# GCN layers: unrolled product pipeline on TensorE, split product and weighting semaphores, early activation-table switches, later wait on the stores

A Trainium2 kernel in raw Bass, reviewed for correctness before it was run.

## The reference

~~~python
import numpy as np
import jax
import jax.numpy as jnp
def _softmax(x, axis=-1):
    return jax.nn.softmax(x, axis=axis)
def _gelu(x):
    return jax.nn.gelu(x, approximate=True)
def _silu(x):
    return jax.nn.silu(x)
def _sigmoid(x):
    return jax.nn.sigmoid(x)
def _layernorm(x, axis=-1, eps=1e-05):
    m = jnp.mean(x, axis=axis, keepdims=True)
    v = jnp.var(x, axis=axis, keepdims=True)
    return (x - m) / jnp.sqrt(v + eps)
def _scatter_add(tgt, idx, src, axis=0):
    return tgt.at[idx].add(src)
def _segment_sum(src, seg, n):
    return jax.ops.segment_sum(src, seg, n)
kernel_name = 'mk_gnn_preln_d2_gnn_r32_a7c874'
def setup_inputs(seed: int=0):
    np.random.seed(seed)
    _w = jnp.asarray
    def _rec_inputs():
        import jax
        import jax.numpy as jnp
        _gk = jax.random.key(seed)
        x = -0.0003713 + 1 * jax.random.normal(jax.random.fold_in(_gk, 1), (3125, 128), jnp.float32)
        _s = jax.random.randint(jax.random.fold_in(_gk, 2), (50000,), 0, 3125, jnp.int32)
        _d = jax.random.randint(jax.random.fold_in(_gk, 3), (50000,), 0, 3125, jnp.int32)
        _loop = jnp.arange(3125, dtype=jnp.int32)
        src = jnp.concatenate([_s, _d, _loop])
        dst = jnp.concatenate([_d, _s, _loop])
        _o = jnp.argsort(dst, stable=True)
        src = src[_o]
        dst = dst[_o]
        edge_type_16 = jax.random.randint(jax.random.fold_in(_gk, 12), (103125,), 0, 16, jnp.int32)
        return (x, src, dst, edge_type_16)
    x, src, dst, edge_type_16 = _rec_inputs()
    def _L0_gnn_setup():
        import jax, jax.numpy as jnp
        import numpy as np
        N, E = (3125, 50000)
        IN_DIM, HID, OUT_DIM = (128, 256, 128)
        LN_EPS = 1e-05
        def _gcn_norm(edge_index, n_nodes):
            loops = jnp.arange(n_nodes, dtype=edge_index.dtype)
            src = jnp.concatenate([edge_index[0], loops])
            dst = jnp.concatenate([edge_index[1], loops])
            deg = jax.ops.segment_sum(jnp.ones_like(dst, dtype=jnp.float32), dst, num_segments=n_nodes)
            dinv = jnp.where(deg > 0, jax.lax.rsqrt(deg), 0.0)
            norm = dinv[src] * dinv[dst]
            return (src, dst, norm)
        def _gcn_conv(x, W, b, src, dst, norm, n_nodes):
            h = x @ W
            msg = h[src] * norm[:, None]
            out = jax.ops.segment_sum(msg, dst, num_segments=n_nodes)
            return out + b
        def _layernorm(x, g, b):
            mu = jnp.mean(x, axis=-1, keepdims=True)
            var = jnp.mean(jnp.square(x - mu), axis=-1, keepdims=True)
            return (x - mu) * jax.lax.rsqrt(var + LN_EPS) * g + b
        key = jax.random.key(seed)
        ks = jax.random.split(key, 16)
        inp = {'x': jax.random.normal(ks[0], (N, IN_DIM), dtype=jnp.float32), 'edge_index': jax.random.randint(ks[1], (2, E), 0, N, dtype=jnp.int32), 'W0': jax.random.normal(ks[2], (IN_DIM, HID), dtype=jnp.float32) * 0.05, 'b0': jnp.zeros((HID,), dtype=jnp.float32), 'W1': jax.random.normal(ks[3], (HID, HID), dtype=jnp.float32) * 0.05, 'b1': jnp.zeros((HID,), dtype=jnp.float32), 'W2': jax.random.normal(ks[4], (HID, HID), dtype=jnp.float32) * 0.05, 'b2': jnp.zeros((HID,), dtype=jnp.float32), 'W3': jax.random.normal(ks[5], (HID, OUT_DIM), dtype=jnp.float32) * 0.05, 'b3': jnp.zeros((OUT_DIM,), dtype=jnp.float32), 'a0': jnp.ones((1,), dtype=jnp.float32), 'a1': jnp.ones((1,), dtype=jnp.float32), 'a2': jnp.ones((1,), dtype=jnp.float32), 'g0': jnp.ones((HID,), dtype=jnp.float32), 'beta0': jnp.zeros((HID,), dtype=jnp.float32), 'g1': jnp.ones((HID,), dtype=jnp.float32), 'beta1': jnp.zeros((HID,), dtype=jnp.float32), 'g2': jnp.ones((HID,), dtype=jnp.float32), 'beta2': jnp.zeros((HID,), dtype=jnp.float32)}
        return inp
    _L0_gnn_all = _L0_gnn_setup()
    _L0_gnn_in = {k: v for k, v in _L0_gnn_all.items() if k in ('W0', 'b0', 'W1', 'b1', 'W2', 'b2', 'W3', 'b3', 'a0', 'a1', 'a2', 'g0', 'beta0', 'g1', 'beta1', 'g2', 'beta2')}
    del _L0_gnn_all
    def _L1_gnn_setup():
        import jax, jax.numpy as jnp
        import numpy as np
        NUM_NODES = 50000
        NUM_RELATIONS = 16
        HIDDEN = 128
        NUM_LAYERS = 3
        NUM_EDGES = 50000
        def _fast_rgcn_layer(x, src, tgt, edge_type, W_r, root_r, bias_r):
            N, d = x.shape
            R = W_r.shape[0]
            seg = tgt * R + edge_type
            msg = x[src]
            agg = jax.ops.segment_sum(msg, seg, num_segments=N * R).reshape(N, R, d)
            cnt = jax.ops.segment_sum(jnp.ones_like(edge_type, dtype=x.dtype), seg, num_segments=N * R).reshape(N, R, 1)
            agg = agg / jnp.clip(cnt, 1.0, None)
            out = jnp.einsum('nrd,rdo->no', agg, W_r)
            out = out + x @ root_r + bias_r
            return out
        key = jax.random.key(seed)
        ks = jax.random.split(key, 6)
        edge_index = jax.random.randint(ks[0], (2, NUM_EDGES), 0, NUM_NODES, dtype=jnp.int64)
        edge_type = jax.random.randint(ks[1], (NUM_EDGES,), 0, NUM_RELATIONS, dtype=jnp.int64)
        scale = 1.0 / np.sqrt(HIDDEN)
        node_init = jax.random.normal(ks[2], (NUM_NODES, HIDDEN), dtype=jnp.float32) * scale
        W = jax.random.normal(ks[3], (NUM_LAYERS, NUM_RELATIONS, HIDDEN, HIDDEN), dtype=jnp.float32) * scale
        root = jax.random.normal(ks[4], (NUM_LAYERS, HIDDEN, HIDDEN), dtype=jnp.float32) * scale
        bias = jnp.zeros((NUM_LAYERS, HIDDEN), dtype=jnp.float32)
        return {'edge_index': edge_index, 'edge_type': edge_type, 'node_init': node_init, 'W': W, 'root': root, 'bias': bias}
    _L1_gnn_all = _L1_gnn_setup()
    _L1_gnn_in = {k: v for k, v in _L1_gnn_all.items() if k in ('W', 'root', 'bias')}
    del _L1_gnn_all
    return {'x': x, 'src': src, 'dst': dst, 'edge_type_16': edge_type_16, 'L0_gnn_W0': _L0_gnn_in['W0'], 'L0_gnn_b0': _L0_gnn_in['b0'], 'L0_gnn_W1': _L0_gnn_in['W1'], 'L0_gnn_b1': _L0_gnn_in['b1'], 'L0_gnn_W2': _L0_gnn_in['W2'], 'L0_gnn_b2': _L0_gnn_in['b2'], 'L0_gnn_W3': _L0_gnn_in['W3'], 'L0_gnn_b3': _L0_gnn_in['b3'], 'L0_gnn_a0': _L0_gnn_in['a0'], 'L0_gnn_a1': _L0_gnn_in['a1'], 'L0_gnn_a2': _L0_gnn_in['a2'], 'L0_gnn_g0': _L0_gnn_in['g0'], 'L0_gnn_beta0': _L0_gnn_in['beta0'], 'L0_gnn_g1': _L0_gnn_in['g1'], 'L0_gnn_beta1': _L0_gnn_in['beta1'], 'L0_gnn_g2': _L0_gnn_in['g2'], 'L0_gnn_beta2': _L0_gnn_in['beta2'], 'L1_gnn_W': _L1_gnn_in['W'], 'L1_gnn_root': _L1_gnn_in['root'], 'L1_gnn_bias': _L1_gnn_in['bias']}
def reference(x, src, dst, edge_type_16, L0_gnn_W0, L0_gnn_b0, L0_gnn_W1, L0_gnn_b1, L0_gnn_W2, L0_gnn_b2, L0_gnn_W3, L0_gnn_b3, L0_gnn_a0, L0_gnn_a1, L0_gnn_a2, L0_gnn_g0, L0_gnn_beta0, L0_gnn_g1, L0_gnn_beta1, L0_gnn_g2, L0_gnn_beta2, L1_gnn_W, L1_gnn_root, L1_gnn_bias):
    import jax
    import jax.numpy as jnp
    def _L0_gnn_ref(x, edge_index, W0, b0, W1, b1, W2, b2, W3, b3, a0, a1, a2, g0, beta0, g1, beta1, g2, beta2):
        import jax, jax.numpy as jnp
        import numpy as np
        N, E = (3125, 50000)
        IN_DIM, HID, OUT_DIM = (128, 256, 128)
        LN_EPS = 1e-05
        def _gcn_norm(edge_index, n_nodes):
            loops = jnp.arange(n_nodes, dtype=edge_index.dtype)
            src = jnp.concatenate([edge_index[0], loops])
            dst = jnp.concatenate([edge_index[1], loops])
            deg = jax.ops.segment_sum(jnp.ones_like(dst, dtype=jnp.float32), dst, num_segments=n_nodes)
            dinv = jnp.where(deg > 0, jax.lax.rsqrt(deg), 0.0)
            norm = dinv[src] * dinv[dst]
            return (src, dst, norm)
        def _gcn_conv(x, W, b, src, dst, norm, n_nodes):
            h = x @ W
            msg = h[src] * norm[:, None]
            out = jax.ops.segment_sum(msg, dst, num_segments=n_nodes)
            return out + b
        def _layernorm(x, g, b):
            mu = jnp.mean(x, axis=-1, keepdims=True)
            var = jnp.mean(jnp.square(x - mu), axis=-1, keepdims=True)
            return (x - mu) * jax.lax.rsqrt(var + LN_EPS) * g + b
        n_nodes = x.shape[0]
        src, dst, norm = _gcn_norm(edge_index, n_nodes)
        layers = [(W0, b0, a0, g0, beta0), (W1, b1, a1, g1, beta1), (W2, b2, a2, g2, beta2)]
        h = x
        for W, b, a, g, beta in layers:
            c = _gcn_conv(h, W, b, src, dst, norm, n_nodes)
            c = c * jax.nn.sigmoid(a)
            c = _layernorm(c, g, beta)
            h = jax.nn.elu(c)
        return _gcn_conv(h, W3, b3, src, dst, norm, n_nodes)
    def _L1_gnn_ref(edge_index, edge_type, node_init, W, root, bias):
        import jax, jax.numpy as jnp
        import numpy as np
        NUM_NODES = 50000
        NUM_RELATIONS = 16
        HIDDEN = 128
        NUM_LAYERS = 3
        NUM_EDGES = 50000
        def _fast_rgcn_layer(x, src, tgt, edge_type, W_r, root_r, bias_r):
            N, d = x.shape
            R = W_r.shape[0]
            seg = tgt * R + edge_type
            msg = x[src]
            agg = jax.ops.segment_sum(msg, seg, num_segments=N * R).reshape(N, R, d)
            cnt = jax.ops.segment_sum(jnp.ones_like(edge_type, dtype=x.dtype), seg, num_segments=N * R).reshape(N, R, 1)
            agg = agg / jnp.clip(cnt, 1.0, None)
            out = jnp.einsum('nrd,rdo->no', agg, W_r)
            out = out + x @ root_r + bias_r
            return out
        src, tgt = (edge_index[0], edge_index[1])
        x = node_init
        for i in range(NUM_LAYERS):
            x = _fast_rgcn_layer(x, src, tgt, edge_type, W[i], root[i], bias[i])
            if i < NUM_LAYERS - 1:
                x = jax.nn.relu(x)
        return x
    edge_index = jnp.stack([src, dst])
    h = jnp.maximum(_layernorm(x, axis=-1), 0.0)
    x = x + _L0_gnn_ref(h, edge_index, L0_gnn_W0, L0_gnn_b0, L0_gnn_W1, L0_gnn_b1, L0_gnn_W2, L0_gnn_b2, L0_gnn_W3, L0_gnn_b3, L0_gnn_a0, L0_gnn_a1, L0_gnn_a2, L0_gnn_g0, L0_gnn_beta0, L0_gnn_g1, L0_gnn_beta1, L0_gnn_g2, L0_gnn_beta2)
    h = jnp.maximum(_layernorm(x, axis=-1), 0.0)
    x = x + _L1_gnn_ref(edge_index, edge_type_16, h, L1_gnn_W, L1_gnn_root, L1_gnn_bias)
    return x
_drawn_inputs = setup_inputs
def setup_inputs(seed=0):
    import zlib
    import numpy as np
    out = dict(_drawn_inputs(seed))
    spreads = {'L0_gnn_b0': (0.0, 0.1),
     'L0_gnn_b1': (0.0, 0.1),
     'L0_gnn_b2': (0.0, 0.1),
     'L0_gnn_b3': (0.0, 0.1),
     'L0_gnn_g0': (1.0, 0.2),
     'L0_gnn_beta0': (0.0, 0.1),
     'L0_gnn_g1': (1.0, 0.2),
     'L0_gnn_beta1': (0.0, 0.1),
     'L0_gnn_g2': (1.0, 0.2),
     'L0_gnn_beta2': (0.0, 0.1),
     'L1_gnn_bias': (0.0, 0.1)}
    factors = {}
    for name, (base, spread) in spreads.items():
        noise = np.random.default_rng([zlib.crc32(name.encode()), seed]).standard_normal(out[name].shape)
        drawn = base * np.exp(spread * noise) if base else spread * noise
        out[name] = jnp.asarray(drawn.astype(out[name].dtype))
    for name, factor in factors.items():
        out[name] = (out[name] * factor).astype(out[name].dtype)
    return out
~~~

## The kernel before

This version passed the check below.

Parts that the change does not touch are left out, as marked.

~~~python
import numpy as np
import concourse.bass as bass
from concourse import mybir
from contextlib import ExitStack
F32, F16, I32 = mybir.dt.float32, mybir.dt.float16, mybir.dt.int32
ALU = mybir.AluOpType
ACT = mybir.ActivationFunctionType
AX = mybir.AxisListType
P = 128
NODES, EDGES = 3125, 103125
BLOCKS = -(-NODES // P)
NPAD = BLOCKS * P
WIN = 20
TILES = -(-EDGES // P)
GT = 4
TPAD = 816
GPAD = TPAD // GT
CHUNK = 48
EDGE_TILES = 808
LAST = EDGES - (TILES - 1) * P
IN_F, HID, REL, RF = 128, 256, 16, 128
F16_TOP = 60000.0
SCALE = 16.0
PAIR_SCALE0 = 1024.0
PAIR_TOP = 30000.0
EPS = 1e-5
PAIRS = EDGE_TILES // GT // 2
SLOT_TILES = 7
SLOTS = SLOT_TILES * P
CAP = 32
SPARE_AT, LAST_AT = 24 * CAP, 25 * CAP
PIECES = 3
SPARE_PAD = 1
ACROSS = 17
SPREAD = [(q, q * ACROSS, min(PAIRS, (q + 1) * ACROSS)) for q in range(-(-PAIRS // ACROSS))]
TAIL_AT = 4630
KEY_AT = 400
# ... lines 38 to 56 left out
class Prog:
    def __init__(self, nc, ctx, dram):
        self.nc, self.ctx, self.d = nc, ctx, dram
        def sb(name, shape, dt):
            return ctx.enter_context(nc.sbuf_tensor(name, shape, dt))
# ... lines 62 to 72 left out
        self.psum = ctx.enter_context(nc.psum_tensor("psum", [P, 8, 512], F32))
        self.n_sem, self.live = 0, []
        self.at = 0
    def sem(self, name):
        self.n_sem += 1
        handle = self.nc.alloc_semaphore(f"{name}_{self.n_sem}")
# ... lines 79 to 94 left out
class Bodies:
# ... lines 96 to 103 left out
    def vector(self, f):
        self.of["vector"] = f
    def tensor(self, f):
        self.of["tensor"] = f
def run(p, fast, general=None):
    def body(name):
        def both(e):
            f = fast.of.get(name)
# ... lines 112 to 129 left out
class Serial:
    def __init__(self, p, steps, iterations):
        self.steps, self.iterations = steps, iterations
        self.done, self.dma, self.passed = p.sem("steps"), p.sem("gathered"), p.sem("passed")
    def body(self, e, me):
        if me == "vector":
            e.sem_inc(self.done)
        per = len(self.steps)
        with e.Fori(0, self.iterations) as i:
            for n, (engine, step) in enumerate(self.steps):
# ... lines 140 to 147 left out
                else:
                    ins.then_inc(self.done, 1)
        e.wait_ge(self.done, self.iterations * per + 1)
def held(eng, sem, value, passed):
    eng.wait_ge(sem, value)
    eng.sem_inc(passed)
def bcast(ap, parts, at, n):
    return ap.rearrange("p (n o) -> p n o", o=1).to_broadcast([parts, n, at])
def prepare(p, t):
# ... lines 157 to 226 left out
    def _(e):
        e.wait_ge(s_ld, 13 * 16)
        e.wait_ge(s_sq, 1)
        e.activation(t.sig[:, 0:3], t.sig[:, 0:3], ACT.Exp, scale=-1.0).then_inc(s_sq, 1)
    @block.tensor
    def _(e):
# ... lines 233 to 235 left out
GW, NW = 400, NPAD // 400
# ... lines 237 to 322 left out
def root_of_degree(e, t, s_dg, s_sq):
    e.wait_ge(s_dg, 2)
    e.activation(t.degr, t.deg, ACT.Sqrt).then_inc(s_sq, 1)
def sum_degrees(e, p, t, s_dg):
    for b in range(BLOCKS):
        m = e.matmul(p.psum[:, 7, b:b + 1], t.cnt[:, b * P:(b + 1) * P], t.ones[0:32, 0:1], start=True, stop=True)
    m.then_inc(s_dg, 1)
def count_relations(p, t):
    nc = p.nc
    G = CHUNK // GT
    ROUNDS = TPAD // CHUNK
# ... lines 334 to 337 left out
    def _(e):
# ... lines 339 to 347 left out
        def adds(r, par):
            e.load(regs, t.gbase[0:1, bass.ds(r * G, G)])
            e.wait_ge(s_mm, r + 3)
            for g in range(G):
                base = e.snap(regs[g], min_val=0, max_val=NODES - 1)
# ... lines 353 to 377 left out
    def _(e):
        e.sem_inc(s_mm, 2)
        def count(r, par):
            e.wait_ge(s_cp, r * 2 + 2)
            e.wait_ge(s_ad, r * G + G)
            for k in range(CHUNK):
                g = k // GT
                m = e.matmul(p.psum[0:32, par, g * WIN:(g + 1) * WIN], t.now_r[par][:, k * 32:(k + 1) * 32],
                             t.now_c[par][:, k * WIN:(k + 1) * WIN], start=(k % GT == 0), stop=(k % GT == GT - 1))
            m.then_inc(s_mm, 1)
        with e.Fori(0, ROUNDS // 2) as i:
            for par in range(2):
# ... lines 390 to 392 left out
def window_weights(p, t):
    nc, d = p.nc, p.d
    NG = EDGE_TILES // GT
    LOAD = 8
# ... lines 397 to 446 left out
ZEROED = 16
def zero_adjacency(e, p, b0, b1):
    return e.memset(p.arena[:, b0 * NPAD:b1 * NPAD].bitcast(F32), 0.0)
def first_norm(p, t, fast):
    nc, d = p.nc, p.d
    s_ld, s_v, s_sq, s_st = p.sem("x"), p.sem("norm"), p.sem("roots"), p.sem("stored")
# ... lines 453 to 461 left out
    def _(e):
        e.dma_start(t.x[:, 0:BLOCKS - 1, :], d["x"][0:whole, :].rearrange("(b p) f -> p b f", p=P)).then_inc(s_ld, 16)
        e.wait_ge(s_v, 1)
        e.dma_start(t.x[0:NODES - whole, BLOCKS - 1, :], d["x"][whole:NODES, :]).then_inc(s_ld, 16)
        e.wait_ge(s_sq, 3)
# ... lines 467 to 471 left out
    def _(e):
# ... lines 473 to 481 left out
        for b in range(BLOCKS):
            v.inc(e.tensor_scalar(t.y[:, b, :], t.x[:, b, :], t.mv[:, b, 0:1], t.rstd[:, b:b + 1],
                                  ALU.subtract, ALU.mult))
        e.wait_ge(s_v, v.n)
        v.link(e, e.tensor_scalar(t.h0[:, :, 0, :], t.y, 0.0, None, ALU.max))
        v.link(e, e.scalar_tensor_tensor(t.h0[:, :, 1, :], t.y, 0.0, t.h0[:, :, 0, :], ALU.max, ALU.subtract))
        e.sem_inc(s_sq)
    @block.scalar
    def _(e):
        e.wait_ge(s_sq, 1)
        e.activation(t.rstd, t.var, ACT.Sqrt).then_inc(s_sq, 1)
    return block
def norm_memory(p):
# ... lines 495 to 503 left out
AT = 8
ASCAL = 7
NKEY = AT + AT - ASCAL
# ... lines 507 to 533 left out
def build_adjacency(p, t):
    G = AT // GT
    ROUNDS = EDGE_TILES // AT
    WIDE = BLOCKS * WIN
# ... lines 538 to 560 left out
    def _(e):
# ... lines 562 to 573 left out
        def keys(r, par):
# ... lines 575 to 577 left out
            e.wait_ge(s_st, r + 2)
            e.wait_ge(s_mm, r * G + 1)
            for k in range(AT):
                e.tensor_scalar(t.oh_k[par][:, k, :], t.iota_h[:, 0:WIDE], t.stage[:, par, 1, k:k + 1], None,
# ... lines 582 to 602 left out
        def adds(r, par, before):
            for g in range(G):
                base = e.snap(regs[par * G + g], min_val=0, max_val=NODES - 1)
                e.wait_ge(s_ct, r * G + g + 2 * G + 1)
                at = adj[:, :, bass.ds(base, WIN)]
                e.tensor_tensor(at, t.counts[par * G + g].rearrange("p (b w) -> p b w", b=BLOCKS), at, ALU.add).then_inc(s_ad, 1)
                e.wait_ge(s_ad, before + g + 1)
# ... lines 610 to 612 left out
        keys(1, 1)
        with e.Fori(0, (ROUNDS - 3) // 2) as i:
            for par in range(2):
                r = i * 2 + par
# ... lines 617 to 635 left out
    def _(e):
        e.sem_inc(s_ct, 2 * G)
        e.sem_inc(s_src, 2)
        def sources(r, par):
            held(e, s_st, r + 2, passed)
            held(e, s_src, r + 2, passed)
            for k in range(ASCAL):
                e.activation(t.away[:, k, :], t.iota_h[:, 0:P], ACT.Abs, bias=t.stage[:, par, 0, k:k + 1],
                             scale=-1.0).then_inc(s_df, 1)
            held(e, s_mm, r * G + 1, passed)
            held(e, s_df, r * ASCAL + ASCAL, passed)
            e.activation(t.oh_s[par][:, 0:ASCAL, :], t.away, ACT.Relu, bias=p.small[:, 3:4],
                         scale=-1.0).then_inc(s_src, 1)
        def take(r, par):
            for g in range(G):
                held(e, s_mm, r * G + g + G + 2, passed)
                held(e, s_ad, r * G + g + BLOCKS + 2 - 2 * G, passed)
                e.activation(t.counts[par * G + g], p.psum[:, 2 * par + g, 0:WIDE], ACT.Copy).then_inc(s_ct, 1)
        def take_placed(r, par):
            held(e, s_gm, r + 2, passed)
            held(e, s_km, r + 1, passed)
            held(e, s_cv, r + 1, passed)
            e.activation(t.valued[:, 0:512], p.psum[:, 4 + 2 * par, :], ACT.Copy).then_inc(s_gv, 1)
            e.activation(t.valued[:, 512:SLOTS], p.psum[:, 5 + 2 * par, 0:SLOTS - 512], ACT.Copy).then_inc(s_gv, 1)
        sources(0, 0)
        sources(1, 1)
        with e.Fori(0, (ROUNDS - 3) // 2) as i:
            for par in range(2):
                r = i * 2 + par
# ... lines 665 to 667 left out
        for r in range(ROUNDS - 3, ROUNDS):
            take(r, r % 2)
            take_placed(r, r % 2)
            if r + 2 < ROUNDS:
                sources(r + 2, r % 2)
    @block.tensor
    def _(e):
        e.sem_inc(s_mm, G + 1)
        e.sem_inc(s_gm)
        e.sem_inc(s_km)
        def turn(r, par):
            for g in range(G):
                upto = (g + 1) * GT
                e.wait_ge(s_src, r + 3)
                e.wait_ge(s_key, r * NKEY + upto + max(0, upto - ASCAL) + 1)
                e.wait_ge(s_ct, r * G + g + 1)
                for k in range(g * GT, g * GT + GT):
                    m = e.matmul(p.psum[:, 2 * par + g, 0:WIDE], t.oh_s[par][:, k, :], t.oh_k[par][:, k, :],
                                 start=(k % GT == 0), stop=(k % GT == GT - 1))
                m.then_inc(s_mm, 1)
        def place(r, par):
            e.wait_ge(s_slot, r * GT + GT)
            e.wait_ge(s_sk, r + 1)
            for c0, c1, bank in ((0, 512, 4 + 2 * par), (512, SLOTS, 5 + 2 * par)):
                for k in range(GT):
                    m = e.matmul(p.psum[:, bank, 0:c1 - c0], t.oh_s[par][:, GT + k, :], t.oh_slot[k][:, c0:c1],
                                 start=(k == 0), stop=(k == GT - 1))
            m.then_inc(s_gm, 1)
# ... lines 696 to 709 left out
        place(0, 0)
        with e.Fori(0, ROUNDS // 2) as i:
            for par in range(2):
                r = i * 2 + par
# ... lines 714 to 718 left out
GB = 5
GROUPS = BLOCKS // GB
GN = GB * P
def general_gcn_memory(p):
# ... lines 723 to 725 left out
    c = p.carve(26000)
    t.sums = c(2 * NPAD).rearrange("p (k n) -> p k n", k=2)
    t.gen_idx, t.gen_to, t.gen_nodes = c(TPAD + BLOCKS, I32), c(TPAD + BLOCKS), c(BLOCKS, I32)
    t.gen_oh, t.gen_iota, t.gen_dst, t.gen_starts = c(GW), c(GW), c(NW), c(NW)
    t.pick, t.halves, t.row = c(1, I32), c(HID, F16), c(HID)
    return t
def general_aggregate(p, t, l, kh):
# ... lines 733 to 740 left out
    for k in range(NW):
        steps.append(one_hot_of_dst(t, k))
        for f in range(kh):
            at = t.sums[:, f, k * GW:(k + 1) * GW]
            steps += [("tensor", lambda e, i, f=f: e.matmul(p.psum[:, 0, 0:GW], t.row[:, f * P:(f + 1) * P], t.gen_oh,
                                                            start=True, stop=True)),
                      ("vector", lambda e, i, at=at: e.tensor_tensor(at, at, p.psum[:, 0, 0:GW], ALU.add))]
    return Serial(p, steps, TPAD + BLOCKS)
def load_input(e, p, l, q):
    f = 2 * (RF if l == 0 else HID)
    h = p.h16[:, :, :, :].rearrange("p b h f -> p (b h f)")[:, 0:BLOCKS * f].rearrange("p (b f) -> p b f", b=BLOCKS)
    return e.dma_start(h[:, q * GB:q * GB + GB],
                       p.d[f"h16_{l}"][q * GN:q * GN + GN].rearrange("(b p) h f -> p b (h f)", p=P))
def gcn_layers(p, fast):
    done, layers = None, []
    for l in range(4):
        layer, done = gcn_layer(p, l, fast, done)
        layers.append(layer)
    block = Bodies()
    for name in layers[0].of:
        def body(e, name=name):
            for layer in layers:
                layer.of[name](e)
        block.of[name] = body
    return block
def gcn_layer(p, l, fast, before):
    nc, d = p.nc, p.d
    last = l == 3
    fin, fout = (RF if l == 0 else HID), (RF if last else HID)
    KH = fin // P
    h = p.h16[:, :, :, :].rearrange("p b h f -> p (b h f)")[:, 0:BLOCKS * 2 * fin].rearrange(
        "p (b h f) -> p b h f", b=BLOCKS, h=2)
    adj = p.arena[:, :].rearrange("p (b n) -> p b n", b=BLOCKS)
    work = p.work[:, :]
    zt = work[:, 0:2 * GN].rearrange("p (k n) -> p k n", k=2)
    u = work[:, 2 * GN:2 * GN + GB * fout].rearrange("p (b f) -> p b f", b=GB)
    ex = work[:, 4 * GN:4 * GN + GB * fout].rearrange("p (b f) -> p b f", b=GB)
    ho = work[:, 6 * GN:8 * GN].bitcast(F16).rearrange("p (b h f) -> p b h f", b=GB, h=2)
    xg = work[:, 6 * GN:7 * GN].rearrange("p (b f) -> p b f", b=GB)
    pair = work[:, 7 * GN:8 * GN].bitcast(F16).rearrange("p (b h f) -> p b h f", b=GB, h=2)
    STORES = 3 if last else 1
    brow, gain, shift = (p.rows[:, k, 0:fout] for k in range(3))
    over = [r.rearrange("p (o f) -> p o f", o=1).to_broadcast([P, GB, fout]) for r in (gain, shift)]
    ln = p.lnbuf
    stats = ln[:, 0:6 * GB].rearrange("p (b s) -> p b s", b=GB)
    mv = ln[:, 30:40].rearrange("p (b s) -> p b s", b=GB)
    var, rstd, tmp, cs, ds = ln[:, 40:45], ln[:, 45:50], ln[:, 50:55], ln[:, 55:60], ln[:, 60:65]
    csig = p.csig[:, :]
    bank = p.psum[:, :, :].rearrange("p a b -> p (a b)")
    s_w, s_mm, s_v, s_a, s_vq, s_st, s_x = (p.sem(n) for n in (
        "weights", "products", "node_ops", "scalar_ops", "asked", "stored", "x"))
    s_next = [p.sem("next_inputs") for _ in range(GROUPS - 1)]
    s_in = (before.inputs if before else [p.sem("inputs") for _ in range(GROUPS - 1)]) + [p.sem("last_input")]
    passed = p.sem("passed")
    NM, NA = KH + 1, KH + (1 if last else 2)
    loop = t = None
    if not fast:
        t = general_gcn_memory(p)
        loop, s_go = general_aggregate(p, t, l, KH), p.sem("constants")
    block = Bodies()
    @block.sync
    def _(e):
        if before is None:
            for q in range(GROUPS - 1):
                load_input(e, p, l, q).then_inc(s_in[q], 16)
        else:
            e.wait_ge(*before.products)
        e.dma_start(p.wts[:, 0:KH, 0:fout], d[f"W{l}"].rearrange("(k p) o -> p k o", p=P)).then_inc(s_w, 16)
        e.dma_start(brow, d[f"b{l}"].partition_broadcast(P)).then_inc(s_w, 16)
        if not last:
            e.dma_start(gain, d[f"g{l}"].partition_broadcast(P)).then_inc(s_w, 16)
            e.dma_start(shift, d[f"beta{l}"].partition_broadcast(P)).then_inc(s_w, 16)
        with e.Fori(0, GROUPS) as i:
            rows = bass.ds(i * GN, GN)
            if last:
                e.wait_ge(s_st, i * (16 * STORES) + 16)
                e.dma_start(xg, d["x_pad"][rows, :].rearrange("(b p) f -> p b f", p=P)).then_inc(s_x, 16)
                e.wait_ge(s_vq, i * 4 + 3)
                e.dma_start(d["x1"][rows, :].rearrange("(b p) f -> p b f", p=P), u).then_inc(s_st, 16)
                e.wait_ge(s_vq, i * 4 + 5)
                e.dma_start(d["rows_0"][rows, :].rearrange("(b p) f -> p b f", p=P), ex).then_inc(s_st, 16)
                e.dma_start(d["pair_0"][rows].rearrange("(b p) h f -> p b (h f)", p=P),
                            pair.rearrange("p b h f -> p b (h f)")).then_inc(s_st, 16)
            else:
                e.wait_ge(s_vq, i * 4 + 5)
                e.dma_start(d[f"h16_{l + 1}"][rows].rearrange("(b p) h f -> p b (h f)", p=P),
                            ho.rearrange("p b h f -> p b (h f)")).then_inc(s_st, 16)
        e.wait_ge(s_st, 16 + GROUPS * 16 * STORES)
    @block.gpsimd
    def _(e):
        if before:
            e.wait_ge(*before.stores)
        load_input(e, p, l, GROUPS - 1).then_inc(s_in[-1], 16)
        e.sem_inc(s_st, 16)
        e.wait_ge(s_in[-1], 16)
        if not fast:
            big = dict(allow_small_or_imprecise_dtypes=True)
            e.iota(t.gen_iota, [[1, GW]], base=0, channel_multiplier=0, **big).then_inc(s_go, 1)
            e.iota(t.gen_starts, [[GW, NW]], base=0, channel_multiplier=0, **big).then_inc(s_go, 1)
            e.iota(t.gen_nodes, [[P, BLOCKS]], base=0, channel_multiplier=1).then_inc(s_go, 1)
            loop.body(e, "gpsimd")
        if not last:
            e.wait_ge(s_mm, (GROUPS - 1) * NM + KH + 1)
            for q in range(GROUPS - 1):
                e.wait_ge(s_st, 16 + (q + 1) * 16)
                load_input(e, p, l + 1, q).then_inc(s_next[q], 16)
            for q in range(GROUPS - 1):
                e.wait_ge(s_next[q], 16)
    @block.tensor
    def _(e):
        e.sem_inc(s_mm)
        e.sem_inc(s_a, NA)
        if not fast:
            loop.body(e, "tensor")
        nc.disable_value_cache = True
        with e.Fori(0, GROUPS) as i:
            if not fast:
                e.wait_ge(s_vq, i * 4 + 1)
                e.sem_inc(s_mm, KH)
            else:
                for q in range(GROUPS):
                    e.wait_ge(s_in[q], 16)
                    for k in range(KH):
                        if q == 0:
                            e.wait_ge(s_a, i * NA + k + 1)
                        for b in range(q * GB, q * GB + GB):
                            for half in range(2):
                                a, z = (b == 0 and half == 0), (b == BLOCKS - 1 and half == 1)
                                wt = h[:, b, half, k * P:(k + 1) * P]
                                e.matmul(bank[:, 1024 * k:1024 * k + 512], wt, adj[:, b, bass.ds(i * GN, 512)],
                                         start=a, stop=z)
                                m = e.matmul(bank[:, 1024 * k + 512:1024 * k + GN], wt,
                                             adj[:, b, bass.ds(i * GN + 512, GN - 512)], start=a, stop=z)
                        if q == GROUPS - 1:
                            m.then_inc(s_mm, 1)
            e.wait_ge(s_w, 16 * (2 if last else 4))
            e.wait_ge(s_a, i * NA + NA + KH)
            e.wait_ge(s_vq, i * 4 + 1)
            for b in range(GB):
                for k in range(KH):
                    m = e.matmul(bank[:, 2048 + b * 256:2048 + b * 256 + fout], zt[:, k, b * P:(b + 1) * P],
                                 p.wts[:, k, 0:fout], start=(k == 0), stop=(k == KH - 1))
            m.then_inc(s_mm, 1)
        nc.disable_value_cache = False
    @block.scalar
    def _(e):
        if not fast:
            e.wait_ge(loop.done, loop.iterations * len(loop.steps) + 1)
        with e.Fori(0, GROUPS) as i:
            held(e, s_mm, i * NM + 1, passed)
            for k in range(KH):
                held(e, s_mm, i * NM + k + 2, passed)
                got = bank[:, 1024 * k:1024 * k + GN] if fast else t.sums[:, k, bass.ds(i * GN, GN)]
                e.activation(zt[:, k, :], got, ACT.Copy).then_inc(s_a, 1)
            held(e, s_vq, i * 4 + 3, passed)
            e.activation(rstd, var, ACT.Sqrt).then_inc(s_a, 1)
            if not last:
                held(e, s_vq, i * 4 + 4, passed)
                e.activation(ex, ex, ACT.Exp).then_inc(s_a, 1)
    @block.vector
    def _(e):
        v = Tally(s_v)
        if before:
            e.wait_ge(*before.stores)
        if not fast:
            e.wait_ge(s_go, 3)
            v.inc(e.memset(t.sums, 0.0))
            v.inc(e.tensor_copy(t.gen_idx[:, 0:TPAD], t.src))
            v.inc(e.tensor_copy(t.gen_idx[:, TPAD:], t.gen_nodes))
            v.inc(e.tensor_copy(t.gen_to[:, 0:TPAD], t.dstf))
            v.link(e, e.tensor_copy(t.gen_to[:, TPAD:], t.gen_nodes))
            loop.body(e, "vector")
        e.wait_ge(s_w, 16 * (2 if last else 4))
        if last:
            v.link(e, e.tensor_copy(csig, p.cols[:, 3, :]))
        else:
            v.inc(e.tensor_scalar(csig, p.cols[:, 3, :], p.small[:, l:l + 1], None, ALU.mult))
            v.link(e, e.tensor_scalar(brow, brow, p.small[:, l:l + 1], None, ALU.mult))
        e.sem_inc(s_vq)
        per = (2 + GB + 1 + 2 * GB + 1 + 5 + GB + 3) if last else (2 + GB + 2 * GB + 1 + 5 + GB + 4 + GB + 2)
        with e.Fori(0, GROUPS) as i:
            v.enter(i, per)
            e.wait_ge(s_st, i * (16 * STORES) + 16)
            v.inc(e.tensor_copy(cs, csig[:, bass.ds(i * GB, GB)]))
            v.link(e, e.tensor_copy(ds, p.cols[:, 1, bass.ds(i * GB, GB)]))
            e.wait_ge(s_mm, i * NM + NM + 1)
            for b in range(GB):
                v.inc(e.scalar_tensor_tensor(u[:, b, :], bank[:, 2048 + b * 256:2048 + b * 256 + fout],
                                             cs[:, b:b + 1], brow, ALU.mult, ALU.add))
            e.wait_ge(s_v, v.now())
            e.sem_inc(s_vq)
            if last:
                e.wait_ge(s_x, i * 16 + 16)
                v.link(e, e.tensor_tensor(u, u, xg, ALU.add))
            moments(v, e, u, stats, mv, GB, passed)
            v.link(e, e.tensor_scalar(var, mv[:, :, 1], EPS, None, ALU.add))
            e.sem_inc(s_vq)
            e.wait_ge(s_a, i * NA + NA + KH + 1)
            inverse_root(v, e, rstd, var, tmp)
            to = ex if last else u
            for b in range(GB):
                v.inc(e.tensor_scalar(to[:, b, :], u[:, b, :], mv[:, b, 0:1], rstd[:, b:b + 1],
                                      ALU.subtract, ALU.mult))
            e.wait_ge(s_v, v.now())
            if last:
                e.sem_inc(s_vq)
                v.link(e, e.tensor_scalar(ex, ex, 0.0, None, ALU.max))
                v.link(e, e.tensor_scalar(pair[:, :, 0, :], ex, PAIR_SCALE0, None, ALU.mult))
                v.link(e, e.scalar_tensor_tensor(pair[:, :, 1, :], ex, PAIR_SCALE0, pair[:, :, 0, :], ALU.mult, ALU.subtract))
                e.sem_inc(s_vq)
            else:
                v.link(e, e.tensor_tensor(u, u, over[0], ALU.mult))
                v.link(e, e.tensor_tensor(u, u, over[1], ALU.add))
                v.link(e, e.tensor_scalar(ex, u, 0.0, None, ALU.min))
                e.sem_inc(s_vq)
                e.wait_ge(s_a, i * NA + NA + KH + 2)
                v.link(e, e.scalar_tensor_tensor(u, u, 0.0, ex, ALU.max, ALU.add))
                for b in range(GB):
                    v.inc(e.tensor_scalar(ex[:, b, :], u[:, b, :], -1.0, ds[:, b:b + 1], ALU.add, ALU.mult))
                e.wait_ge(s_v, v.now())
                v.link(e, e.tensor_copy(ho[:, :, 0, :], ex))
                v.link(e, e.tensor_tensor(ho[:, :, 1, :], ex, ho[:, :, 0, :], ALU.subtract))
                e.sem_inc(s_vq)
            v.leave(GROUPS)
    done = Bag()
    done.products = s_mm, 1 + GROUPS * NM
    done.stores = s_st, 16 + GROUPS * 16
    done.inputs = s_next
    return block, done
ROUND = 16
def relation_memory(p):
    t = Bag()
    c = p.carve(0)
    t.hrows = c(NPAD).rearrange("p (b f) -> p b f", b=BLOCKS)
    t.ht, t.acc = c(NPAD), c(NPAD)
    t.wr = c(REL * RF).rearrange("p (r o) -> p r o", r=REL)
    t.root, t.bias = c(RF), c(1)
    t.idx, t.rels, t.dsti = c(EDGE_TILES, I32), c(EDGE_TILES, I32), c(EDGE_TILES, I32)
    t.weight = c(EDGE_TILES)
    t.iota = c(REL)
    t.msg = c(3 * RF).rearrange("p (k n) -> p k n", k=3)
    t.pick = c(1, I32)
    t.gen_oh, t.gen_iota, t.gen_dst, t.gen_starts = c(GW), c(GW), c(NW), c(NW)
    t.gen_rel, t.gen_types, t.gen_to, t.gen_y = c(REL), c(EDGE_TILES), c(EDGE_TILES), c(REL * RF)
    t.x1 = c(NPAD).rearrange("p (b f) -> p b f", b=BLOCKS)
    return t
def relations_general(p, t):
    parts, done = [], None
    for stage in range(4):
        part, done = relation_setup(p, t) if stage == 0 else relation_layer_general(p, t, stage - 1, done)
        parts.append(part)
    block = Bodies()
    for name in parts[0].of:
        def body(e, name=name):
            for part in parts:
                part.of[name](e)
        block.of[name] = body
    return block
def relation_setup(p, t):
    d = p.d
    s_ld, s_io, s_tr, s_ev, s_r, s_done = (p.sem(n) for n in (
        "loaded", "iota", "transposed", "evacuated", "rows", "set_up"))
    block = Bodies()
    @block.sync
    def _(e):
        e.dma_start(t.dsti, d["dst_pt"][:, 0:EDGE_TILES]).then_inc(s_ld, 16)
        e.dma_start(t.rels, d["typ_pt"][:, 0:EDGE_TILES]).then_inc(s_ld, 16)
        e.dma_start(t.idx, d["src_pt"][:, 0:EDGE_TILES]).then_inc(s_ld, 16)
        e.dma_start(t.weight, d["w_pt"][:, 0:EDGE_TILES]).then_inc(s_ld, 16)
        e.dma_start(t.hrows, d["rows_0"].rearrange("(b p) f -> p b f", p=P)).then_inc(s_r, 16)
        e.wait_ge(s_ld, 4 * 16)
# ... lines 1012 to 1022 left out
    def _(e):
# ... lines 1024 to 1026 left out
        for g in range(7):
            n = min(4, BLOCKS - 4 * g)
            e.wait_ge(s_tr, g + 1)
            e.tensor_copy(t.ht[:, g * 512:g * 512 + n * P], p.psum[:, g, 0:n * P]).then_inc(s_ev, 1)
    @block.tensor
    def _(e):
        e.wait_ge(s_r, 16)
        for b in range(BLOCKS):
            m = e.transpose(p.psum[:, b // 4, (b % 4) * P:(b % 4 + 1) * P], t.hrows[:, b, :], p.ident[:, :])
            if b % 4 == 3 or b == BLOCKS - 1:
                m.then_inc(s_tr, 1)
    return block, s_done
def general_relations(p, t, l):
    y = p.psum[:, 2:6, :].rearrange("p a (c o) -> p (a c) o", o=RF)
    by_o = t.gen_y.rearrange("p (r o) -> p o r", r=REL)
    steps = [("vector", lambda e, i: e.tensor_copy(t.pick, t.idx[:, bass.ds(i, 1)])),
             ("gpsimd", lambda e, i: e.indirect_dma_start(
                 out=t.msg[:, 0, :], out_offset=None, in_=p.d[f"rows_{l}"][:, :],
                 in_offset=bass.IndirectOffsetOnAxis(ap=t.pick, axis=0))),
             ("tensor", lambda e, i: e.transpose(p.psum[:, 1, 0:P], t.msg[:, 0, :], p.ident[:, :])),
             ("vector", lambda e, i: e.tensor_copy(t.msg[:, 1, :], p.psum[:, 1, 0:P]))]
    for q in range(4):
        steps.append(("tensor", lambda e, i, q=q: e.matmul(
            p.psum[:, 2 + q, :], t.msg[:, 1, :], t.wr[:, 4 * q:4 * q + 4, :].rearrange("p r o -> p (r o)"),
            start=True, stop=True)))
# ... lines 1052 to 1059 left out
    for k in range(NW):
        at = t.acc[:, k * GW:(k + 1) * GW]
        steps += [one_hot_of_dst(t, k),
                  ("tensor", lambda e, i: e.matmul(p.psum[:, 0, 0:GW], t.msg[:, 2, :], t.gen_oh, start=True, stop=True)),
                  ("vector", lambda e, i, at=at: e.tensor_tensor(at, at, p.psum[:, 0, 0:GW], ALU.add))]
    return Serial(p, steps, EDGE_TILES)
def relation_layer_general(p, t, l, before):
    d = p.d
    last = l == 2
    s_ld, s_x1, s_rt, s_ac, s_fr, s_hr, s_so, s_done = (p.sem(n) for n in (
        "weights", "x1", "root", "root_added", "freed", "by_nodes", "stored", "layer_done"))
    loop = general_relations(p, t, l)
    block = Bodies()
    @block.sync
# ... lines 1074 to 1095 left out
    def _(e):
        e.wait_ge(before, 1)
        loop.body(e, "gpsimd")
    @block.vector
    def _(e):
# ... lines 1101 to 1106 left out
        e.wait_ge(s_ac, 7)
        loop.body(e, "vector")
        if not last:
            e.tensor_scalar(t.ht, t.acc, 0.0, None, ALU.max).then_inc(s_ac, 1)
            e.wait_ge(s_ac, 8)
        e.sem_inc(s_fr)
        for g in range(7):
# ... lines 1114 to 1121 left out
            else:
                e.tensor_copy(t.hrows[:, 4 * g:4 * g + n, :], part).then_inc(s_hr, 1)
    @block.tensor
    def _(e):
        e.wait_ge(before, 1)
# ... lines 1127 to 1130 left out
        e.wait_ge(s_ac, 7)
        loop.body(e, "tensor")
        e.wait_ge(s_fr, 1)
        for b in range(BLOCKS):
            m = e.transpose(p.psum[:, b // 4, (b % 4) * P:(b % 4 + 1) * P],
                            (t.acc if last else t.ht)[:, b * P:(b + 1) * P], p.ident[:, :])
            if b % 4 == 3 or b == BLOCKS - 1:
                m.then_inc(s_fr, 1)
    return block, s_done
def slot_memory(p, t):
# ... lines 1141 to 1143 left out
    at = TAIL_AT + n
    half = SLOTS // 2
    w = p.work[:, :]
    free = t.work_used
    t.oh_slot = [h[:, at:at + half], h[:, at + half:at + 2 * half], w[:, free:free + half], w[:, free + half:free + 2 * half]]
    t.oh_slot = [a.bitcast(F16) for a in t.oh_slot]
    at += 2 * half
    keys = (PAIRS * SLOT_TILES + 1) // 2
    t.keys_of_slots = h[:, at:at + keys].bitcast(F16)[:, 0:PAIRS * SLOT_TILES]
# ... lines 1153 to 1176 left out
def slots(p, t):
# ... lines 1178 to 1187 left out
    def _(e):
        e.sem_inc(s_asked)
        e.wait_ge(s_sum, 1)
        e.dma_start(d["spare"][:, :], t.blocks_i[0:1, :]).then_inc(s_st, 16)
        e.wait_ge(s_st, 16)
    @block.gpsimd
# ... lines 1194 to 1306 left out
NG = EDGE_TILES // GT
KEYS = REL * WIN
BATCH = 8
HALF = BATCH // 2
TURN = 2 * BATCH
TP = TURN // 2
TURNS = NG // TURN
REST = NG - TURNS * TURN
RP = REST // 2
NB = 2 * TURNS + 2
G_AHEAD = 4
CHUNKS = [(c, 4 * c, min(BLOCKS, 4 * c + 4)) for c in range(7)]
TURN_BANK = (0, 1, 3, 4, 5)
OUT, GATHER = 2, 4
MM0, EV0, AD0 = 4, 2, TURN
PICKS = 6 * (TURNS + 1)
HOT_PAIR = GT + SLOT_TILES
# ... lines 1324 to 1348 left out
def relations(p, t):
# ... lines 1350 to 1361 left out
    block = Bodies()
    def got(l, j, turn):
        return 16 * GT * (l * (TURNS + (1 if j < RP else 0)) + turn + 1)
    def uses(slot):
        return len(range(slot, PAIRS, G_AHEAD))
    @block.sync
    def _(e):
# ... lines 1369 to 1373 left out
        e.dma_start(t.gbase, d["gbase"].partition_broadcast(P)).then_inc(s_ky, 16)
        e.dma_start(t.spare[0:1, :], d["spare"][:, :]).then_inc(s_sb, 16)
        def weights(l):
            e.dma_start(t.wr, d["W"][l].rearrange("r f o -> f r o")).then_inc(s_w, 16)
            e.dma_start(t.root, d["root"][l]).then_inc(s_w, 16)
            e.dma_start(t.bias, d["bias"][l].rearrange("(o b) -> o b", b=1)).then_inc(s_w, 16)
        def inverses(h, rows, n):
            e.dma_start(t.winv[h][:, 0:n, :], d["winv"][rows].rearrange("g r w -> g (r w)")
# ... lines 1382 to 1459 left out
    def _(e):
# ... lines 1461 to 1470 left out
        def root(l):
            e.wait_ge(s_w, 48 * (l + 1))
            e.wait_ge(s_ht, 7 * l + 7)
            for c, b0, b1 in CHUNKS:
# ... lines 1475 to 1487 left out
        for l in range(3):
# ... lines 1489 to 1507 left out
            def sums_gathered(turn, j):
                at = turn * TURN + (l * NG + 2 * j)
                e.wait_ge(s_got[j], turn * (16 * GT) + got(l, j, 0))
                e.wait_ge(s_oh, turn * (TP * HOT_PAIR) + ((l * PAIRS + j) * HOT_PAIR + GT))
                e.wait_ge(s_ev, at + (EV0 - 1))
                for tile in range(GT):
                    for half in range(2):
                        m = e.matmul(p.psum[:, 0, 0:KEYS], t.msg[:, j, tile, half, :], t.oh[:, j % 2, tile, :],
                                     start=(tile == 0 and half == 0), stop=(tile == GT - 1 and half == 1))
                m.then_inc(s_mm, 1)
            def sums_filled(turn, j):
                at = turn * TURN + (l * NG + 2 * j)
# ... lines 1520 to 1522 left out
                for tile in range(SLOT_TILES):
                    for half in range(2):
                        m = e.matmul(p.psum[:, 1, 0:KEYS], t.smsg[:, j % 2, tile, half, :], t.soh[:, j % 2, tile, :],
                                     start=(tile == 0 and half == 0), stop=(tile == SLOT_TILES - 1 and half == 1))
                m.then_inc(s_mm, 1)
            def apply(turn, h, groups):
                e.wait_ge(s_ev, turn * TURN + (EV0 + l * NG + h * BATCH + groups))
# ... lines 1530 to 1573 left out
    def _(e):
# ... lines 1575 to 1594 left out
        def rooted(l):
            e.wait_ge(s_w, 48 * (l + 1))
            for c, b0, b1 in CHUNKS:
                e.wait_ge(s_rt, 7 * l + c + 1)
# ... lines 1599 to 1607 left out
        for l in range(3):
# ... lines 1609 to 1636 left out
            if not last:
                for h, g1 in ((0, TURNS * TURN + BATCH), (1, NG)):
                    e.wait_ge(s_mm, MM0 + l * NG + g1)
                    pick(h, h * HALF, HALF)
                e.wait_ge(s_sc, l + 1)
# ... lines 1642 to 1649 left out
    def _(e):
# ... lines 1651 to 1668 left out
        def mean(l, turn, k):
            h = k // BATCH
            e.wait_ge(s_mm, turn * TURN + (MM0 + l * NG + k + 1))
            e.scalar_tensor_tensor(t.agg[h][:, :, k % BATCH, :],
                                   p.psum[:, k % 2, 0:KEYS].rearrange("p (r w) -> p r w", r=REL),
# ... lines 1674 to 1676 left out
        def means(l, turn, h, pairs, ahead):
            e.wait_ge(s_wi[h], turn * 16 + 16 * (l * (TURNS + 1) + 1))
            for j in range(h * HALF, h * HALF + pairs):
                if j < ahead:
                    if (j + 1) % HALF == 0:
                        e.wait_ge(s_pk, turn * 6 + (PICKS * l + 3 * ((j + 1) // HALF) + 3))
                    e.wait_ge(s_mm, turn * TURN + (MM0 + l * NG + 2 * j))
                    onehots((j + 1) % TP)
                mean(l, turn, 2 * j)
# ... lines 1686 to 1708 left out
        for l in range(3):
# ... lines 1710 to 1722 left out
            else:
                e.wait_ge(s_ad, AD0 + (l + 1) * NG)
                for c, b0, b1 in CHUNKS:
                    e.tensor_scalar(t.ht[:, b0 * P:b1 * P], t.acc[:, b0 * P:b1 * P], 0.0, None, ALU.max).then_inc(s_ht, 1)
            for c, b0, b1 in CHUNKS:
                part = p.psum[:, TURN_BANK[c % 5], 0:(b1 - b0) * P].rearrange("p (b f) -> p b f", f=RF)
# ... lines 1729 to 1774 left out
def scratch(nc, dram):
    def make(name, shape, dt):
        dram[name] = nc.dram_tensor(name, shape, dt).ap()
# ... lines 1778 to 1805 left out
def kernel(**inputs):
# ... lines 1807 to 1824 left out
    for n, a in given.items():
        dram[n] = nc.dram_tensor("in_" + n, a.shape, mybir.dt.from_np(a.dtype), kind="ExternalInput").ap()
    dram["out"] = nc.dram_tensor("out", (NODES, RF), F32, kind="ExternalOutput").ap()
# ... lines 1828 to 1831 left out
~~~

## The change

The change keeps TensorE busy across node groups. On the fast path it issues the next group's first adjacency product before the current group's weight multiply, with static addresses and one semaphore each for products and weighted results. ScalarE runs a one-column dummy Sqrt or Exp ahead of the real one, so that the table switch falls into waiting time. In the first three layers VectorE now waits for the previous store only just before it rewrites `ho`.

~~~diff
--- before.py
+++ after.py
@@ -784,16 +784,17 @@
     ln = p.lnbuf
     stats = ln[:, 0:6 * GB].rearrange("p (b s) -> p b s", b=GB)
     mv = ln[:, 30:40].rearrange("p (b s) -> p b s", b=GB)
     var, rstd, tmp, cs, ds = ln[:, 40:45], ln[:, 45:50], ln[:, 50:55], ln[:, 55:60], ln[:, 60:65]
+    spare = ln[:, 65:66]
     csig = p.csig[:, :]
     bank = p.psum[:, :, :].rearrange("p a b -> p (a b)")
-    s_w, s_mm, s_v, s_a, s_vq, s_st, s_x = (p.sem(n) for n in (
-        "weights", "products", "node_ops", "scalar_ops", "asked", "stored", "x"))
+    s_w, s_pr, s_wm, s_v, s_a, s_vq, s_st, s_x = (p.sem(n) for n in (
+        "weights", "products", "weighted", "node_ops", "scalar_ops", "asked", "stored", "x"))
     s_next = [p.sem("next_inputs") for _ in range(GROUPS - 1)]
     s_in = (before.inputs if before else [p.sem("inputs") for _ in range(GROUPS - 1)]) + [p.sem("last_input")]
     passed = p.sem("passed")
-    NM, NA = KH + 1, KH + (1 if last else 2)
+    NA = KH + (1 if last else 2)
     loop = t = None
     if not fast:
         t = general_gcn_memory(p)
         loop, s_go = general_aggregate(p, t, l, KH), p.sem("constants")
@@ -839,65 +840,80 @@
             e.iota(t.gen_starts, [[GW, NW]], base=0, channel_multiplier=0, **big).then_inc(s_go, 1)
             e.iota(t.gen_nodes, [[P, BLOCKS]], base=0, channel_multiplier=1).then_inc(s_go, 1)
             loop.body(e, "gpsimd")
         if not last:
-            e.wait_ge(s_mm, (GROUPS - 1) * NM + KH + 1)
+            e.wait_ge(s_pr, GROUPS * KH)
             for q in range(GROUPS - 1):
                 e.wait_ge(s_st, 16 + (q + 1) * 16)
                 load_input(e, p, l + 1, q).then_inc(s_next[q], 16)
             for q in range(GROUPS - 1):
                 e.wait_ge(s_next[q], 16)
     @block.tensor
     def _(e):
-        e.sem_inc(s_mm)
+        e.sem_inc(s_wm)
         e.sem_inc(s_a, NA)
-        if not fast:
-            loop.body(e, "tensor")
         nc.disable_value_cache = True
-        with e.Fori(0, GROUPS) as i:
-            if not fast:
-                e.wait_ge(s_vq, i * 4 + 1)
-                e.sem_inc(s_mm, KH)
-            else:
-                for q in range(GROUPS):
-                    e.wait_ge(s_in[q], 16)
-                    for k in range(KH):
-                        if q == 0:
-                            e.wait_ge(s_a, i * NA + k + 1)
-                        for b in range(q * GB, q * GB + GB):
-                            for half in range(2):
-                                a, z = (b == 0 and half == 0), (b == BLOCKS - 1 and half == 1)
-                                wt = h[:, b, half, k * P:(k + 1) * P]
-                                e.matmul(bank[:, 1024 * k:1024 * k + 512], wt, adj[:, b, bass.ds(i * GN, 512)],
-                                         start=a, stop=z)
-                                m = e.matmul(bank[:, 1024 * k + 512:1024 * k + GN], wt,
-                                             adj[:, b, bass.ds(i * GN + 512, GN - 512)], start=a, stop=z)
-                        if q == GROUPS - 1:
-                            m.then_inc(s_mm, 1)
+        def product(i, k):
+            at = 1024 * (k if KH == 2 else i % 2)
+            for q in range(GROUPS):
+                e.wait_ge(s_in[q], 16)
+                if q == 0:
+                    e.wait_ge(s_a, (i if KH == 2 else max(i - 1, 0)) * NA + k + 1)
+                for b in range(q * GB, q * GB + GB):
+                    for half in range(2):
+                        a, z = (b == 0 and half == 0), (b == BLOCKS - 1 and half == 1)
+                        wt = h[:, b, half, k * P:(k + 1) * P]
+                        e.matmul(bank[:, at:at + 512], wt, adj[:, b, i * GN:i * GN + 512], start=a, stop=z)
+                        m = e.matmul(bank[:, at + 512:at + GN], wt, adj[:, b, i * GN + 512:i * GN + GN], start=a, stop=z)
+            m.then_inc(s_pr, 1)
+        def weigh(i):
             e.wait_ge(s_w, 16 * (2 if last else 4))
             e.wait_ge(s_a, i * NA + NA + KH)
             e.wait_ge(s_vq, i * 4 + 1)
             for b in range(GB):
                 for k in range(KH):
                     m = e.matmul(bank[:, 2048 + b * 256:2048 + b * 256 + fout], zt[:, k, b * P:(b + 1) * P],
                                  p.wts[:, k, 0:fout], start=(k == 0), stop=(k == KH - 1))
-            m.then_inc(s_mm, 1)
+            m.then_inc(s_wm, 1)
+        if fast:
+            product(0, 0)
+            for i in range(GROUPS):
+                if KH == 2:
+                    product(i, 1)
+                if i + 1 < GROUPS:
+                    product(i + 1, 0)
+                weigh(i)
+        else:
+            loop.body(e, "tensor")
+            with e.Fori(0, GROUPS) as i:
+                e.wait_ge(s_vq, i * 4 + 1)
+                e.sem_inc(s_pr, KH)
+                weigh(i)
         nc.disable_value_cache = False
     @block.scalar
     def _(e):
         if not fast:
             e.wait_ge(loop.done, loop.iterations * len(loop.steps) + 1)
-        with e.Fori(0, GROUPS) as i:
-            held(e, s_mm, i * NM + 1, passed)
+        def group(i):
+            held(e, s_wm, i + 1, passed)
             for k in range(KH):
-                held(e, s_mm, i * NM + k + 2, passed)
-                got = bank[:, 1024 * k:1024 * k + GN] if fast else t.sums[:, k, bass.ds(i * GN, GN)]
+                held(e, s_pr, i * KH + k + 1, passed)
+                at = 1024 * (k if KH == 2 or not fast else i % 2)
+                got = bank[:, at:at + GN] if fast else t.sums[:, k, bass.ds(i * GN, GN)]
                 e.activation(zt[:, k, :], got, ACT.Copy).then_inc(s_a, 1)
+            e.activation(spare, spare, ACT.Sqrt)
             held(e, s_vq, i * 4 + 3, passed)
             e.activation(rstd, var, ACT.Sqrt).then_inc(s_a, 1)
             if not last:
+                e.activation(spare, spare, ACT.Exp)
                 held(e, s_vq, i * 4 + 4, passed)
                 e.activation(ex, ex, ACT.Exp).then_inc(s_a, 1)
+        if fast:
+            for i in range(GROUPS):
+                group(i)
+        else:
+            with e.Fori(0, GROUPS) as i:
+                group(i)
     @block.vector
     def _(e):
         v = Tally(s_v)
         if before:
@@ -919,12 +935,13 @@
         e.sem_inc(s_vq)
         per = (2 + GB + 1 + 2 * GB + 1 + 5 + GB + 3) if last else (2 + GB + 2 * GB + 1 + 5 + GB + 4 + GB + 2)
         with e.Fori(0, GROUPS) as i:
             v.enter(i, per)
-            e.wait_ge(s_st, i * (16 * STORES) + 16)
+            if last:
+                e.wait_ge(s_st, i * (16 * STORES) + 16)
             v.inc(e.tensor_copy(cs, csig[:, bass.ds(i * GB, GB)]))
             v.link(e, e.tensor_copy(ds, p.cols[:, 1, bass.ds(i * GB, GB)]))
-            e.wait_ge(s_mm, i * NM + NM + 1)
+            e.wait_ge(s_wm, i + 2)
             for b in range(GB):
                 v.inc(e.scalar_tensor_tensor(u[:, b, :], bank[:, 2048 + b * 256:2048 + b * 256 + fout],
                                              cs[:, b:b + 1], brow, ALU.mult, ALU.add))
             e.wait_ge(s_v, v.now())
@@ -957,14 +974,15 @@
                 v.link(e, e.scalar_tensor_tensor(u, u, 0.0, ex, ALU.max, ALU.add))
                 for b in range(GB):
                     v.inc(e.tensor_scalar(ex[:, b, :], u[:, b, :], -1.0, ds[:, b:b + 1], ALU.add, ALU.mult))
                 e.wait_ge(s_v, v.now())
+                e.wait_ge(s_st, i * 16 + 16)
                 v.link(e, e.tensor_copy(ho[:, :, 0, :], ex))
                 v.link(e, e.tensor_tensor(ho[:, :, 1, :], ex, ho[:, :, 0, :], ALU.subtract))
                 e.sem_inc(s_vq)
             v.leave(GROUPS)
     done = Bag()
-    done.products = s_mm, 1 + GROUPS * NM
+    done.products = s_wm, 1 + GROUPS
     done.stores = s_st, 16 + GROUPS * 16
     done.inputs = s_next
     return block, done
 ROUND = 16
~~~

## The check

The check is the build for the chip, then a run in the instruction-level simulator with its race detector on. The run must end, and the outputs must be finite and agree with the reference within bounds. The ways it can end:

A. it passes
B. a data race: two accesses to the same memory (SBUF, PSUM or DRAM) that nothing orders, a PSUM bank conflict among them
C. a semaphore race: a wait that different increments can meet, or an increment or clear that is not ordered with a wait and can change what the wait sees
D. deadlock or hang: instructions wait on each other for ever, whether the build finds the cycle, the simulator stops, or the run times out
E. NaN or inf turns up in an output or on the way
F. wrong values: finite, but they differ from the reference by more than the check allows
G. a read of memory that was never written or still holds another tile's data, or an access out of bounds
H. the build refuses the kernel: no space, an operand or instruction that the hardware rules do not allow, or a check of the builder such as low-precision accumulation
I. the chip stops the program with an error

## The review, before the run

**Product semaphores.** With KH=2, `s_pr` rises in the order (0,0), (0,1), (1,0), (1,1), so ScalarE's `i * KH + k + 1` names the right product. With KH=1 it is simply `i + 1`. The total is `GROUPS * KH`, which is what gpsimd awaits before it overwrites `h16`. Safe.

**Product banks.** For KH=2, k=0 uses banks 0–1 and k=1 uses banks 2–3. `product(i, k)` waits for `s_a >= i*NA + k + 1`. With the initial NA, that is the copy of group i-1. For KH=1 the two bank pairs alternate, and `max(i - 1, 0) * NA + 1` is the copy of group i-2. Safe. Across layers, `weigh(4)` has already waited for every copy.

**Weighted banks 4–6 and `zt`.** `weigh(i)` waits for `s_vq >= i*4 + 1`, so VectorE has finished group i-1. VectorE waits for `s_wm >= i + 2`, which is `weigh(i)` given the initial 1. ScalarE's `held(e, s_wm, i + 1, passed)` protects `zt` from `weigh(i-1)`. Safe.

**Deadlock.** `product(i+1, 0)` waits for the copy of (i, 0), or with KH=1 only for that of group i-1. That copy needs only `weigh(i-1)`, `product(i, 0)` and the end of ScalarE's previous group, all issued earlier. No cycle.

**Stores.** In the first three layers the store reads only `ho` (work 6GN:8GN). `u` and `ex` occupy 2GN:6GN, so the later wait `i * 16 + 16` still covers the real hazard. Store 0 still follows gpsimd's initial increment, through `s_vq`.

**General path.** `sem_inc(s_pr, KH)` and the loop-variable waits match, and `i % 2` is never evaluated there. One extra semaphore per layer looks affordable.

**`spare`: least trust.** `e.activation(spare, spare, ACT.Sqrt)` and `e.activation(spare, spare, ACT.Exp)` both read and write `ln[:, 65:66]`, and neither has a `then_inc`. Nothing can therefore wait for either of them through an increment of its own.

- Within a group, the only wait between Sqrt and Exp is `held(e, s_vq, i * 4 + 3, passed)`. Its chain runs back through `weigh(i)` to the `zt` copies, which precede the dummy Sqrt. It does not prove that Sqrt's write landed.
- The real `rstd` Sqrt increments `s_a`, but ScalarE waits for nothing derived from that before the dummy Exp.
- From Exp in group i to Sqrt in group i+1, the waits are `s_wm` for `weigh(i)`, `s_vq` for `i*4+4`, and products. On the fast path none follows the dummy Exp.

Each pair is a read after write on one engine with no completion semaphore. The Trainium skill's VectorE page says same-engine order does not make such a read safe, and reports the same stale read for a ScalarE accumulator output used as the next op's scale. The kernel itself follows that rule on ScalarE. `sources` increments `s_df`, then uses `held(e, s_df, ...)` before reading `t.away`, and uses `held(e, s_src, ...)` before rewriting it. The new column has no such guard.

**Contents of `spare`.** No visible line writes column 65 first; the named slices end at 65. If it is uninitialised, the first Sqrt reads NaN, and a finite check on intermediates would stop there, before the race. Even from 0, the chain x → exp(sqrt(x)) gives 1, 2.7, 5.2, 9.8, 23, 119, about 5e4, then overflow at the eighth step, in layer 1. Nothing consumes the column, so the output stays clean. The width of `lnbuf` is not shown; a 65-column buffer would put the slice out of bounds.

The result values otherwise follow the same arithmetic as before. The expected failure is the unordered access to `spare` in layer 0, group 0. NaN from the same column is the main rival.

A 0.16, B 0.43, C 0.02, D 0.02, E 0.25, F 0.01, G 0.06, H 0.04, I 0.01

Forecast: B.

## The result

The version read memory that it had not written, or went out of bounds.

~~~text
RuntimeError: Attempt to read data for sbuf tensor lnbuf (id: 15) accessed memory that's uninitialized
~~~

## The repair

A later version passed the same check. Against the failing version:

~~~diff
--- before.py
+++ after.py
@@ -782,20 +782,20 @@
     brow, gain, shift = (p.rows[:, k, 0:fout] for k in range(3))
     over = [r.rearrange("p (o f) -> p o f", o=1).to_broadcast([P, GB, fout]) for r in (gain, shift)]
     ln = p.lnbuf
     stats = ln[:, 0:6 * GB].rearrange("p (b s) -> p b s", b=GB)
     mv = ln[:, 30:40].rearrange("p (b s) -> p b s", b=GB)
     var, rstd, tmp, cs, ds = ln[:, 40:45], ln[:, 45:50], ln[:, 50:55], ln[:, 55:60], ln[:, 60:65]
     spare = ln[:, 65:66]
     csig = p.csig[:, :]
     bank = p.psum[:, :, :].rearrange("p a b -> p (a b)")
-    s_w, s_pr, s_wm, s_v, s_a, s_vq, s_st, s_x = (p.sem(n) for n in (
-        "weights", "products", "weighted", "node_ops", "scalar_ops", "asked", "stored", "x"))
+    s_w, s_tb, s_pr, s_wm, s_v, s_a, s_vq, s_st, s_x = (p.sem(n) for n in (
+        "weights", "tables", "products", "weighted", "node_ops", "scalar_ops", "asked", "stored", "x"))
     s_next = [p.sem("next_inputs") for _ in range(GROUPS - 1)]
     s_in = (before.inputs if before else [p.sem("inputs") for _ in range(GROUPS - 1)]) + [p.sem("last_input")]
     passed = p.sem("passed")
     NA = KH + (1 if last else 2)
     loop = t = None
     if not fast:
         t = general_gcn_memory(p)
         loop, s_go = general_aggregate(p, t, l, KH), p.sem("constants")
     block = Bodies()
@@ -887,30 +887,34 @@
             with e.Fori(0, GROUPS) as i:
                 e.wait_ge(s_vq, i * 4 + 1)
                 e.sem_inc(s_pr, KH)
                 weigh(i)
         nc.disable_value_cache = False
     @block.scalar
     def _(e):
         if not fast:
             e.wait_ge(loop.done, loop.iterations * len(loop.steps) + 1)
+        per_dummy = 1 if last else 2
+        e.sem_inc(s_tb)
         def group(i):
             held(e, s_wm, i + 1, passed)
             for k in range(KH):
                 held(e, s_pr, i * KH + k + 1, passed)
                 at = 1024 * (k if KH == 2 or not fast else i % 2)
                 got = bank[:, at:at + GN] if fast else t.sums[:, k, bass.ds(i * GN, GN)]
                 e.activation(zt[:, k, :], got, ACT.Copy).then_inc(s_a, 1)
-            e.activation(spare, spare, ACT.Sqrt)
+            held(e, s_tb, i * per_dummy + 1, passed)
+            e.activation(spare, p.small[:, 3:4], ACT.Sqrt).then_inc(s_tb, 1)
             held(e, s_vq, i * 4 + 3, passed)
             e.activation(rstd, var, ACT.Sqrt).then_inc(s_a, 1)
             if not last:
-                e.activation(spare, spare, ACT.Exp)
+                held(e, s_tb, i * per_dummy + 2, passed)
+                e.activation(spare, p.small[:, 3:4], ACT.Exp).then_inc(s_tb, 1)
                 held(e, s_vq, i * 4 + 4, passed)
                 e.activation(ex, ex, ACT.Exp).then_inc(s_a, 1)
         if fast:
             for i in range(GROUPS):
                 group(i)
         else:
             with e.Fori(0, GROUPS) as i:
                 group(i)
     @block.vector
~~~

## Which parts matter

Each of these was run through the same check:

- only the part of the repair at lines 791 to 792 (from `s_w, s_pr, s_wm, s_v, s_a, s_vq, s_st, s_x = (p.sem(n) for n in (`) of the failing version: read memory that it had not written, or went out of bounds, as before
- the repair without its part at lines 903 to 903 (from `e.activation(spare, spare, ACT.Sqrt)`) of the failing version: read memory that it had not written, or went out of bounds, as before
- the repair without its part at lines 907 to 907 (from `e.activation(spare, spare, ACT.Exp)`) of the failing version: failed with a data race ("RaceCondition: Single-core race (core 0) / READ(lnbuf) without proper synchronization with prior op WRITE(lnbuf) which is Activation instruction #1349, but this READ is only synchronized with Activation instructions through #1348. / Prior Instruction I-5724 : ACT Activation out=[dt.float32@lnbuf_set+65:[[68, 128], [1, 1]]] in=[dt.float32@small_set+3:[[4, 128], [1, 1]], 0, 1, 0] func=ActivationFunctionType.Sqrt  update:S[tables_70]++1")

## Why

The fault is the new line `e.activation(spare, spare, ACT.Sqrt)` in the scalar body. `spare` is `ln[:, 65:66]`, one column past the slices of `lnbuf` that the layer already used: `stats`, `mv`, `var`, `rstd`, `tmp`, `cs` and `ds` end at column 65. The only printed lines that write column 65 are the two dummy activations, and both also take it as input.

The first dummy to run is the Sqrt of layer 0, group 0. Before it, ScalarE passes the waits on `s_wm` and `s_pr` and copies the product into `zt`; none of these writes the column. The Sqrt then reads 128 values that nothing has stored, and the simulator stops with "Attempt to read data for sbuf tensor lnbuf (id: 15) accessed memory that's uninitialized". No earlier write to the column exists at that point, so there is nothing yet for the race detector to compare.

The column is inside the tensor: the race message of the third run prints a row step of 68 for `lnbuf_set+65`. The result is therefore an unwritten read and not an access out of bounds.

A second fault lies behind the first. `e.activation(spare, spare, ACT.Exp)` reads what the Sqrt wrote, and no wait covers that write. The repair without its part at line 907 gets past the Sqrt and then fails with a race: the prior operation is an Activation with function Sqrt that writes column 65 and carries the `s_tb` increment, and the READ(lnbuf) is synchronized only up to the Activation before it.

The parts of the repair divide as follows.

- The part at line 903 removes the reported failure: without it, the same error returns. The operative change is the input `p.small[:, 3:4]`, a column the kernel already uses as the bias of the Relu in `sources`. After that the Sqrt only writes `spare`.
- The part at line 907 removes the race. It contains both a new source for the Exp and a wait on `s_tb` with an increment. With the new source no instruction reads `spare` at all.
- The part at lines 791 to 792 only declares `s_tb`. Applied alone it leaves the uninitialised read.

`s_tb` starts at 1. With two dummies per group, the Sqrt of group i waits for 2i+1 and raises the count to 2i+2; the Exp waits for 2i+2 and raises it to 2i+3, which is the next Sqrt's value. In the last layer, one dummy per group waits for i+1. Within a layer, these waits order successive writes of the same column.

This is a cure and not a silenced check: the unwritten input is gone. The unrolled products, the `s_pr`/`s_wm` split and the later wait on the stores stay as they were, and the repaired version passes, so they have no part in the failure.

The evidence does not settle whether the waits on `s_tb` are needed once both dummies read `p.small[:, 3:4]`. No run changes the sources alone. Writing column 65 once before the layers would end the uninitialised read, but the Sqrt-to-Exp race would remain (not run).

## On a chip

The code shows no harm to the results: only the dummy activations read `spare`, so neither leftover bytes nor a stale value in it reaches an output. What a chip holds in an SBUF column that was never written is not shown, and no run on a chip is shown.

## The review in hindsight

The review found the right instruction and the right column: "No visible line writes column 65 first; the named slices end at 65." It then drew the wrong outcome from this: "If it is uninitialised, the first Sqrt reads NaN, and a finite check on intermediates would stop there, before the race." Here the read of a column never written is an outcome of its own, G, and it stops the run at the read, before any value is judged. The weight went to E (0.25), and G got 0.06.

That same sentence also puts this failure ahead of the race. Choosing B therefore assumed that some line had already written the column. The printed code points the other way: the slice `spare` is new in this change, no other printed slice covers column 65, and both writers take it as input. The setup lines that are left out could have held a clear of the whole tensor, so some doubt was fair.

The race argument was confirmed for its first pair. The run without the line 907 part reports the unordered Sqrt-to-Exp read that the review described; no run shows its other pair, from Exp to the next group's Sqrt.

## What to carry to other kernels

When a change adds an instruction whose result is thrown away, such as a dummy activation to bring on a table switch, check its input as strictly as a real one: some earlier line must write it, and that write must be ordered before the read. An in-place dummy on a fresh scratch column reads before anything writes, and a chain of such dummies also needs a completion wait or an explicit drain between each and the next. Giving the dummy an input that is already initialised removes the unwritten read. Here two faults shared one buffer, and the one on the first access was reported first and hid the other.
